# Convolution of channel groups 2 and 3 moved from two 64-row halves to four 32-row quarters, with new slab and tap layouts and a new span schedule

A Trainium2 kernel in raw Bass, reviewed for correctness before it was run.

## The reference

~~~python
import numpy as np
import jax
import jax.numpy as jnp
def _softmax(x, axis=-1):
    return jax.nn.softmax(x, axis=axis)
def _gelu(x):
    return jax.nn.gelu(x, approximate=True)
def _silu(x):
    return jax.nn.silu(x)
def _sigmoid(x):
    return jax.nn.sigmoid(x)
def _layernorm(x, axis=-1, eps=1e-05):
    m = jnp.mean(x, axis=axis, keepdims=True)
    v = jnp.var(x, axis=axis, keepdims=True)
    return (x - m) / jnp.sqrt(v + eps)
def _scatter_add(tgt, idx, src, axis=0):
    return tgt.at[idx].add(src)
def _segment_sum(src, seg, n):
    return jax.ops.segment_sum(src, seg, n)
kernel_name = 'mk_adaln_ffn_d1_seqx_r8_f404a4'
def setup_inputs(seed: int=0):
    np.random.seed(seed)
    _w = jnp.asarray
    def _rec_inputs():
        import jax
        import jax.numpy as jnp
        _rk = jax.random.key(seed)
        x = -0.000125 + 0.9999 * jax.random.normal(jax.random.fold_in(_rk, 1), (128, 32, 512), jnp.float32)
        _lenS = 32 - jax.random.randint(jax.random.fold_in(_rk, 7), (128,), 0, max(1, 32 // 4) + 1, jnp.int32)
        _lenS2 = 32 - jax.random.randint(jax.random.fold_in(_rk, 8), (128,), 0, max(1, 32 // 4) + 1, jnp.int32)
        cond_128 = 0.0061147 + 1.02565 * jax.random.normal(jax.random.fold_in(_rk, 11), (128, 128), jnp.float32)
        fside_S_0 = -0.022604 + 0.987366 * jax.random.normal(jax.random.fold_in(_rk, 12), (32,), jnp.float32)
        return (x, cond_128, fside_S_0)
    x, cond_128, fside_S_0 = _rec_inputs()
    def _L0_cond_setup():
        import jax, jax.numpy as jnp
        import numpy as np
        from jax import lax
        N, C_IN, L = (32, 32, 512)
        C_OUT, K, GROUPS = (32, 9, 4)
        C_DIM, PAD, STRIDE = (128, 4, 1)
        key = jax.random.key(seed)
        k1, k2, k3, k4, k5 = jax.random.split(key, 5)
        x = jax.random.normal(k1, (N, C_IN, L), dtype=jnp.float32)
        c = jax.random.normal(k2, (N, C_DIM), dtype=jnp.float32)
        weight = jax.random.normal(k3, (C_OUT, C_IN // GROUPS, K), dtype=jnp.float32)
        c_weight = jax.random.normal(k4, (C_OUT, C_DIM), dtype=jnp.float32)
        bias = jax.random.normal(k5, (C_OUT,), dtype=jnp.float32)
        return {'x': x, 'c': c, 'weight': weight, 'c_weight': c_weight, 'bias': bias}
    _L0_cond_all = _L0_cond_setup()
    _L0_cond_in = {k: v for k, v in _L0_cond_all.items() if k in ('weight', 'c_weight')}
    del _L0_cond_all
    def _L0_ffn_setup():
        import jax, jax.numpy as jnp
        import numpy as np
        HIDDEN = 512
        INTER = 1376
        B, S = (2, 256)
        QMAX = 127.0
        def fake_quant(t, axis):
            s = jnp.max(jnp.abs(t), axis=axis, keepdims=True) / QMAX
            s = jnp.maximum(s, 1e-08)
            q = jnp.clip(jnp.round(t / s), -QMAX - 1.0, QMAX) * s
            return t + jax.lax.stop_gradient(q - t)
        def qlinear(x, w):
            xq = fake_quant(x, axis=-1)
            wq = fake_quant(w, axis=1)
            return jnp.einsum('bsh,oh->bso', xq, wq)
        key = jax.random.key(seed)
        k0, k1, k2, k3 = jax.random.split(key, 4)
        x = jax.random.normal(k0, (B, S, HIDDEN), dtype=jnp.float32)
        sc_h = 1.0 / np.sqrt(HIDDEN)
        sc_i = 1.0 / np.sqrt(INTER)
        w_gate = jax.random.normal(k1, (INTER, HIDDEN), dtype=jnp.float32) * sc_h
        w_up = jax.random.normal(k2, (INTER, HIDDEN), dtype=jnp.float32) * sc_h
        w_down = jax.random.normal(k3, (HIDDEN, INTER), dtype=jnp.float32) * sc_i
        return {'x': x, 'w_gate': w_gate, 'w_up': w_up, 'w_down': w_down}
    _L0_ffn_all = _L0_ffn_setup()
    _L0_ffn_in = {k: v for k, v in _L0_ffn_all.items() if k in ('w_gate', 'w_up', 'w_down')}
    del _L0_ffn_all
    return {'x': x, 'cond_128': cond_128, 'fside_S_0': fside_S_0, 'L0_cond_weight': _L0_cond_in['weight'], 'L0_cond_c_weight': _L0_cond_in['c_weight'], 'L0_ffn_w_gate': _L0_ffn_in['w_gate'], 'L0_ffn_w_up': _L0_ffn_in['w_up'], 'L0_ffn_w_down': _L0_ffn_in['w_down']}
def reference(x, cond_128, fside_S_0, L0_cond_weight, L0_cond_c_weight, L0_ffn_w_gate, L0_ffn_w_up, L0_ffn_w_down):
    import jax
    import jax.numpy as jnp
    def _L0_cond_ref(x, c, weight, c_weight, bias):
        import jax, jax.numpy as jnp
        import numpy as np
        from jax import lax
        N, C_IN, L = (32, 32, 512)
        C_OUT, K, GROUPS = (32, 9, 4)
        C_DIM, PAD, STRIDE = (128, 4, 1)
        out = lax.conv_general_dilated(x, weight, window_strides=(STRIDE,), padding=[(PAD, PAD)], dimension_numbers=('NCH', 'OIH', 'NCH'), feature_group_count=GROUPS)
        ctx = jnp.einsum('nd,od->no', c, c_weight)
        out = out + ctx[:, :, None] + bias[None, :, None]
        return out
    def _L0_ffn_ref(x, w_gate, w_up, w_down):
        import jax, jax.numpy as jnp
        import numpy as np
        HIDDEN = 512
        INTER = 1376
        B, S = (2, 256)
        QMAX = 127.0
        def fake_quant(t, axis):
            s = jnp.max(jnp.abs(t), axis=axis, keepdims=True) / QMAX
            s = jnp.maximum(s, 1e-08)
            q = jnp.clip(jnp.round(t / s), -QMAX - 1.0, QMAX) * s
            return t + jax.lax.stop_gradient(q - t)
        def qlinear(x, w):
            xq = fake_quant(x, axis=-1)
            wq = fake_quant(w, axis=1)
            return jnp.einsum('bsh,oh->bso', xq, wq)
        gate = qlinear(x, w_gate)
        up = qlinear(x, w_up)
        h = jax.nn.silu(gate) * up
        return qlinear(h, w_down)
    x = x + _L0_ffn_ref(_L0_cond_ref(x, cond_128, L0_cond_weight, L0_cond_c_weight, fside_S_0), L0_ffn_w_gate, L0_ffn_w_up, L0_ffn_w_down)
    return x
_drawn_inputs = setup_inputs
def setup_inputs(seed=0):
    import zlib
    import numpy as np
    out = dict(_drawn_inputs(seed))
    spreads = {}
    factors = {}
    for name, (base, spread) in spreads.items():
        noise = np.random.default_rng([zlib.crc32(name.encode()), seed]).standard_normal(out[name].shape)
        drawn = base * np.exp(spread * noise) if base else spread * noise
        out[name] = jnp.asarray(drawn.astype(out[name].dtype))
    for name, factor in factors.items():
        out[name] = (out[name] * factor).astype(out[name].dtype)
    return out
~~~

## The kernel before

This version passed the check below.

Parts that the change does not touch are left out, as marked.

~~~python
from contextlib import ExitStack
import concourse.bass as bass
from concourse import mybir
ALU = mybir.AluOpType
ACT = mybir.ActivationFunctionType
F32 = mybir.dt.float32
BF16 = mybir.dt.bfloat16
I16 = mybir.dt.int16
AX_X = mybir.AxisListType.X
P = 128
QMAX = 127.0
SMALLEST_SCALE = 1e-8
MAGIC = 12582912.0
LOW = 0x4200
PAD = 4
STEP = 8
FIRST = 2
SECOND = 5
def adaln_ffn(nc, x, x_first, x_slabs, cond_ctx_bias, taps, w_gate_up, w_down, out):
    N, C, L = x.shape
    CI = P // (2 * STEP)
    GROUPS = C // CI
    INTER = w_down.shape[1]
    assert N == P and CI == 8 and L == 512
    KT = L // P
    JT = -(-INTER // P)
    TAIL = INTER - (JT - 1) * P
    assert w_gate_up.shape == (JT * P, 2, L)
    SPAN = 512 // CI
    SPANS = L // SPAN
    SLOTS = GROUPS * SPANS
    PAIRS = SPANS // 2
    BLOCKS = (SPAN + 2 * PAD) // STEP
    REACH = STEP + 2 * PAD
    BAND = CI * REACH
    NEW = SPAN // STEP
    SLAB_BLOCKS = PAIRS * NEW + 1
    SLAB = SLAB_BLOCKS * N
    HALVES = (slice(0, P // 2), slice(P // 2, P))
    assert BLOCKS == NEW + 1
    assert x_slabs.shape == (GROUPS, P, SLAB) and x_first.shape == (P, BAND + FIRST * N)
    assert taps.shape == (P, (GROUPS - 1) * BAND)
    TPG = CI * P
    TILES = C
    PIECES = ((0, 512), (512, 512), (1024, INTER - 1024))
    NP = len(PIECES)
    LAST_PARTS = ((0, 320), (320, L))
    H_BUFS, SG_BUFS, HQ_BUFS, HQT_BUFS, XO_BUFS, YQ_BUFS, WDQ_BUFS = 3, 2, 2, 6, 4, 4, 2
    LAG = 4
    LATE = 8
    W_SLOTS = 10
    LAST_BY_DVE = 864
    LAST = TILES - 1
    ENDING = TILES - 2
    assert ENDING == 30
    FRONT = 8
    with ExitStack() as ctx:
        def sb(name, shape, dt=F32):
            return ctx.enter_context(nc.sbuf_tensor(name, shape, dt))
        def sem(name):
            return ctx.enter_context(nc.semaphore(name))
        xq_mem = sb("xq_mem", [P, C * KT * N], BF16)
        wgu_t = sb("wgu_t", [P, 2, KT, INTER], BF16)
        wd_t = sb("wd_t", [P, JT, L], BF16)
        wd_scale_row = sb("wd_scale_row", [P, L])
        gu_scale_row = sb("gu_scale_row", [P, 2, INTER])
        sg_mem = sb("sg_mem", [P, SG_BUFS * INTER])
        slab0_taps0 = sb("slab0_taps0", [P, BAND + SLAB])
        slab1 = sb("slab1", [P, SLAB])
        y_mem = sb("y_mem", [P, CI * L])
        h_mem = sb("h_mem", [P, H_BUFS * INTER])
        hq_mem = sb("hq_mem", [P, (HQ_BUFS + HQT_BUFS) * (JT * P // 2) + 2 * L])
        yq_mem = sb("yq_mem", [P, YQ_BUFS * L], BF16)
        xo_mem = sb("xo_mem", [P, XO_BUFS * L])
        band_rest = sb("band_rest", [P, (GROUPS - 1) * BAND])
        ident = sb("ident", [P, P])
        ident_bf = sb("ident_bf", [P, P], BF16)
        small_sb = sb("small_sb", [P, N + 2 * C])
        silu_trial = sb("silu_trial", [P, 1])
        ones = nc.const_aps.tensor(1.0, [P, 512], BF16)
        shift = sb("shift", [P, C])
        gu_max = sb("gu_max", [P, JT, 9])
        gu_scale_mem = sb("gu_scale", [P, JT, 3, 4])
        gu_scale = gu_scale_mem[:, :, 0, 0:2]
# ... lines 85 to 87 left out
        d_inv = sb("d_inv", [P, KT])
        y_part = sb("y_part", [P, 2, CI, SPANS // 2])
        y_max = sb("y_max", [P, 2, CI + 1])
        x_scale_mem = sb("x_scale", [P, GROUPS, 3, 4])
        x_inv = sb("x_inv", [P, GROUPS, CI + 1])
        h_max = sb("h_max", [P, C])
        last_tops = sb("last_tops", [P, 2])
        h_scale = sb("h_scale", [P, C])
        h_inv = sb("h_inv", [P, C])
        slab0 = slab0_taps0[:, BAND:]
        slab_words = [slab0, slab1[:, :]]
        slabs = [words.rearrange("p (b n) -> p b n", n=N) for words in slab_words]
        def pair_blocks(k):
            g, i = divmod(k, PAIRS)
            return slabs[g % 2][:, NEW * i:NEW * i + BLOCKS, :]
        def new_words(k):
            i = k % PAIRS
            return slice(N * (NEW * i + (1 if i else 0)), N * (NEW * i + BLOCKS))
        def x_scale_of(i):
            g, c = divmod(i, CI)
            return x_scale_mem[:, g, c // 3, c % 3:c % 3 + 1]
        def band(g):
            words = band_rest[:, BAND * (g - 1):BAND * g] if g else slab0_taps0[:, 0:BAND]
            return words.rearrange("p (c o) -> p c o", c=CI)
        xq_t = xq_mem[:, :].rearrange("p (g k t) -> p g k t", g=GROUPS, k=KT)
# ... lines 113 to 115 left out
        W_WORDS = 2 * L
        W_LOW = 6
        assert W_LOW * W_WORDS <= hq_mem.shape[1] and (W_SLOTS - W_LOW) * W_WORDS <= h_mem.shape[1]
        w_in = [(hq_mem[:, W_WORDS * s:W_WORDS * (s + 1)] if s < W_LOW else
                 h_mem[:, W_WORDS * (s - W_LOW):W_WORDS * (s - W_LOW + 1)]).rearrange("p (m l) -> p m l", m=2)
                for s in range(W_SLOTS)]
        def low_half(words):
            return words.bitcast(BF16).rearrange("p (l h) -> p h l", h=2)[:, 0, :]
        W_LAST = hq_mem.shape[1] - INTER
        assert W_LAST >= W_WORDS * 5
        wd_in = [slab0[:, INTER * i:INTER * (i + 1)] for i in range(KT - 1)] + [hq_mem[:, W_LAST:]]
        HQ_WORDS = JT * P // 2
# ... lines 128 to 136 left out
        xo = xo_mem[:, :].rearrange("p (c l) -> p c l", c=XO_BUFS)
        assert LATE * L <= SLAB and LATE % XO_BUFS == 0
        xo_late = slab0[:, 0:LATE * L].rearrange("p (c l) -> p c l", c=LATE)
        def xo_of(i):
            return xo[:, i % XO_BUFS, :] if i < TILES - LATE else xo_late[:, i - (TILES - LATE), :]
        banks = [ctx.enter_context(nc.psum_tensor(f"bank{i}", [P, 512], F32)) for i in range(8)]
        gate_bank, up_bank, down_bank = banks[0:2], banks[2:4], banks[4:6]
        xq_bank, w_bank = gate_bank, up_bank
        def conv_bank(q):
            return banks[(6, 7, 4, 5)[q % 4] if q < FRONT or q >= 3 * SPANS else (6, 7)[q % 2]]
        def conv_before(q):
            return q - 2 if FRONT + 2 <= q < 3 * SPANS + 2 else q - 4
        BY_ACT = [2, 4, 5] + list(range(8, 18)) + list(range(19, 32, 2))
        BY_DVE = [q for q in range(SLOTS) if q not in BY_ACT]
        def halves(bank):
            return bank[:, :].bitcast(BF16)
        small_in = sem("small_in")
        first_in = sem("first_in")
        second_in = sem("second_in")
        pair_in = [sem(f"pair_in{k}") for k in range(SLOTS // 2)]
        w_tile_in = [sem(f"w_tile_in{s}") for s in range(W_SLOTS)]
        wd_tile_in = [sem(f"wd_tile_in{o}") for o in range(KT)]
        ident_step = sem("ident_step")
        ctx_done = sem("ctx_done")
        shift_ready = sem("shift_ready")
        conv_done = sem("conv_done")
        y_ready = sem("y_ready")
        conv_copied = sem("conv_copied")
        y_shifted = sem("y_shifted")
        taps_1_in = sem("taps_1_in")
        taps_rest_in = sem("taps_rest_in")
        y_part_ready = sem("y_part_ready")
        y_max_ready = sem("y_max_ready")
        x_scale_ready = sem("x_scale_ready")
        x_inv_ready = sem("x_inv_ready")
        y_rounded = sem("y_rounded")
        yq_ready = sem("yq_ready")
        yq_turned = [sem(f"yq_turned{b}") for b in range(YQ_BUFS)]
        xq_turned = sem("xq_turned")
        xq_copied = sem("xq_copied")
# ... lines 177 to 217 left out
        ROW_PARTS = ((0, 4), (4, 8), (8, JT))
        XQ_USES = [("scales", 0, 0), ("scales", 0, 1), ("tokens", 0, 0), ("scales", 1, 0), ("scales", 1, 1),
                   ("scales", 2, 0), ("scales", 2, 1)]
        XQ_BANKS = [gate_bank[0], gate_bank[1], gate_bank[0], gate_bank[1], up_bank[1], down_bank[1], down_bank[0]]
        W_LATE = 6
        BY_PE = 2
        def use(kind, part, m):
            return XQ_USES.index((kind, part, m))
        def xq_bank_of(n):
            return XQ_BANKS[n]
        def w_bank_of(j):
            return w_bank[j % 2] if j < W_LATE else down_bank[j % 2]
        LOOP = 7
        PAIRS_AT = {7: 9, 9: 10, 11: 11}
        FOURS_AT = {17: 3 * PAIRS, 19: 3 * PAIRS + 2}
        CHANNELS_AT = {7: [10, 11], 8: [12, 13], 9: [14, 15]}
        CHANNELS_AT.update({first + i: [c + 2 * i, c + 2 * i + 1]
                            for first, c in ((13, 2 * CI), (22, 3 * CI)) for i in range(CI // 2)})
        LOADS_AT = {7: 10, 9: 11, 11: 12, 13: 13, 15: 14, 17: 15}
        def spans_at(i, by):
            first = 2 * FOURS_AT.get(i, PAIRS_AT.get(i, 0))
            n = 4 if i in FOURS_AT else 2 if i in PAIRS_AT else 0
            return [q for q in range(first, first + n) if q in by]
        def down_bank_of(i):
            return banks[6 + i % 2] if TILES - 3 <= i < TILES - 1 else down_bank[i % 2]
        def conv_bank_free(engine, q):
            if q in BY_ACT:
                engine.wait_ge(conv_copied, BY_ACT.index(q) + 1)
            else:
                engine.wait_ge(y_ready, BY_DVE.index(q) + 1)
        def y_free(engine, g):
            engine.wait_ge(yq_ready, CI * (1 if g == 2 else 3) - BY_PE)
            engine.wait_ge(xq_turned, use("tokens", 0, 0) + 1)
        def rows(j):
            return P if j < JT - 1 else TAIL
        block = ctx.enter_context(nc.Block())
        @block.sync
        def _(sp):
            def load_first():
                sp.dma_start(slab0_taps0[:, 0:BAND + FIRST * N], x_first).then_inc(first_in, 16)
            def load_third():
                words = slice(SECOND * N, BLOCKS * N)
                sp.dma_start(slab0[:, words], x_slabs[0, :, words]).then_inc(pair_in[0], 16)
            def load_pair(k):
                g, i = divmod(k, PAIRS)
                if i == 0 and g == 2:
                    sp.wait_ge(wdq_ready, KT - 1)
                elif i == 0 and g == 3:
                    sp.wait_ge(conv_done, 2 * SPANS)
                words = new_words(k)
                sp.dma_start(slab_words[g % 2][:, words], x_slabs[g, :, words]).then_inc(pair_in[k], 16)
            def load_taps_of_group_1():
                sp.dma_start(band_rest[:, 0:BAND], taps[:, 0:BAND]).then_inc(taps_1_in, 16)
            def load_other_taps():
                sp.dma_start(band_rest[:, BAND:], taps[:, BAND:]).then_inc(taps_rest_in, 16)
            def load_w(j):
                if j >= W_SLOTS:
                    sp.wait_ge(w_turned, j - W_SLOTS + 1)
                sp.dma_start(w_in[j % W_SLOTS], w_gate_up[P * j:P * (j + 1), :, :])\
                    .then_inc(w_tile_in[j % W_SLOTS], 16)
            def load_w_down(o):
                if o == KT - 1:
                    sp.wait_ge(w_turned, 6)
                else:
                    sp.wait_ge(conv_done, SPANS)
                sp.dma_start(wd_in[o], w_down[P * o:P * (o + 1), :]).then_inc(wd_tile_in[o], 16)
            def turn_w_down(o):
                sp.wait_ge(wdq_ready, o + 1)
# ... lines 286 to 306 left out
            def load_late_residuals():
                sp.wait_ge(conv_done, 3 * SPANS)
                sp.dma_start(xo_late, x[:, TILES - LATE:TILES, :]).then_inc(late_residuals_in, 16)
            def store(i):
# ... lines 311 to 314 left out
                sp.dma_start(out[:, i, :], xo_of(i))\
                    .then_inc(stored[i % XO_BUFS] if i < TILES - LATE else late_stored, 16)
            def store_end_of_last():
                cols = slice(*LAST_PARTS[1])
# ... lines 319 to 338 left out
            load_w(6)
            load_pair(6)
            load_w(7)
            load_w(8)
            load_w(9)
            load_w(10)
            load_pair(7)
            load_w_down(0)
            load_w_down(1)
            load_w_down(2)
            load_w_down(3)
            load_other_taps()
            turn_yq(2)
            turn_yq(3)
            turn_yq(4)
            turn_w_down(0)
            turn_yq(5)
            turn_yq(6)
            turn_w_down(1)
            turn_w_down(2)
            load_pair(8)
            turn_hq(0)
            turn_w_down(3)
            turn_yq(7)
            turn_hq(1)
            load_pair(9)
            turn_hq(2)
            turn_hq(3)
            load_residual(2)
            load_residual(3)
            load_residual(0)
            turn_hq(4)
            load_residual(1)
            turn_yq(8)
            store(0)
            turn_hq(5)
            next_residual(4)
            turn_yq(9)
            store(1)
            for i in range(LOOP, ENDING + 1):
                if i in LOADS_AT:
                    load_pair(LOADS_AT[i])
                if i == 15:
                    load_late_residuals()
                for n in CHANNELS_AT.get(i - 1, []):
                    turn_yq(n)
                store(i - LAG - 1)
                next_residual(i - LAG - 2 + XO_BUFS)
                turn_hq(i - 1)
            store(26)
            turn_hq(30)
# ... lines 390 to 399 left out
        def _(pool):
# ... lines 401 to 406 left out
            def round_w(j):
                r = rows(j)
                pool.wait_ge(gu_inv_ready, j + 1)
                for m in range(2):
                    wj = w_in[j % W_SLOTS][0:r, m, :]
                    last = pool.tensor_scalar(wj, wj, gu_inv[0:r, j, m:m + 1], MAGIC + LOW, ALU.mult, ALU.add)
                last.then_inc(w_rounded, 1)
            def convert_down(o):
                pool.wait_ge(d_rounded, o + 1)
# ... lines 416 to 426 left out
            for b in range(WDQ_BUFS):
                pool.memset(wdq[b][:, INTER:JT * P], 0.0).then_inc(pad_zero, 1)
            def shift_span(q):
                g, i = divmod(q, SPANS)
                span = y[g][:, :, SPAN * i:SPAN * (i + 1)]
                pool.wait_ge(shift_ready, 1)
                pool.wait_ge(conv_copied, BY_ACT.index(q) + 1)
                pool.tensor_tensor(span, span, shift[:, CI * g:CI * (g + 1)].unsqueeze(2).broadcast_to([P, CI, SPAN]),
                                   ALU.add).then_inc(y_shifted, 1)
            def scale_silu(i, p):
# ... lines 437 to 440 left out
                pool.wait_ge(silu_done, NP * i + p + 1)
                pool.tensor_tensor(s, s, gu_scale_row[:, 1, at:at + n], ALU.mult).then_inc(silu_scaled, 1)
            def add_residual(i):
                if i < TILES - LATE:
                    pool.wait_ge(residual_in[i % XO_BUFS], 16 * (i // XO_BUFS + 1))
                else:
                    pool.wait_ge(late_residuals_in, 16)
                pool.wait_ge(down_scaled, i + 1)
                pool.tensor_tensor(xo_of(i), xo_of(i), down_out[:, i % 2, :], ALU.add).then_inc(out_ready, 1)
            def add_first_of_last():
# ... lines 451 to 499 left out
            scale_silu(4, 1)
            convert_y(7)
            scale_silu(4, 2)
            scale_silu(5, 0)
            scale_silu(5, 1)
            shift_span(12)
            shift_span(13)
            shift_span(14)
            shift_span(15)
            shift_span(16)
            shift_span(17)
            scale_silu(5, 2)
            scale_silu(6, 0)
            scale_silu(6, 1)
            scale_silu(6, 2)
            add_residual(0)
            add_residual(1)
            convert_y(8)
            convert_y(9)
            for i in range(LOOP, ENDING):
                scale_silu(i, 0)
                add_residual(i - LAG - 1)
                scale_silu(i, 1)
                for q in spans_at(i, BY_ACT):
# ... lines 524 to 540 left out
        def _(act):
            words = slice(FIRST * N, SECOND * N)
            act.dma_start(slab0[:, words], x_slabs[0, :, words]).then_inc(second_in, 16)
            act.dma_start(small_sb[:, :], cond_ctx_bias).then_inc(small_in, 16)
            act.activation(silu_trial[:, :], ones[:, 0:1], ACT.Silu)
            def copy_span(q):
                g, i = divmod(q, SPANS)
                if g >= 2 and q == min(p for p in BY_ACT if p // SPANS == g):
                    y_free(act, g)
                act.wait_ge(conv_done, q + 1)
                act.activation(y[g][:, :, SPAN * i:SPAN * (i + 1)],
                               conv_bank(q)[:, :].rearrange("p (c l) -> p c l", c=CI), ACT.Copy).then_inc(conv_copied, 1)
            def round_y(n):
                g, c = divmod(n, CI)
# ... lines 555 to 569 left out
            def copy_xq(n):
# ... lines 571 to 573 left out
                if kind == "scales":
                    first, last = P * ROW_PARTS[part][0], min(P * ROW_PARTS[part][1], INTER)
                    act.activation(gu_scale_row[:, m, first:last], bank[:, 0:last - first], ACT.Copy).then_inc(xq_copied, 1)
                else:
                    act.activation(xq_t[:, 0, :, 2 * P * m:2 * P * (m + 1)],
# ... lines 579 to 588 left out
            def round_h(i):
                hi = h[i % H_BUFS][:, LAST_BY_DVE if i == TILES - 1 else 0:]
                act.wait_ge(h_inv_ready, i + 1)
                act.activation(hi, hi, ACT.Copy, bias=MAGIC, scale=h_inv[:, i:i + 1]).then_inc(h_rounded, 1)
            def convert_h(i):
                act.wait_ge(h_rounded, i + 1)
# ... lines 595 to 657 left out
            round_y(7)
            silu(5, 1)
            round_h(1)
            convert_h(1)
            round_h(2)
            round_h(3)
            copy_down_row()
            convert_h(2)
            convert_h(3)
            copy_span(16)
            copy_span(17)
            round_h(4)
            silu(5, 2)
            silu(6, 0)
            silu(6, 1)
            convert_h(4)
            silu(6, 2)
            round_h(5)
            convert_h(5)
            round_y(8)
# ... lines 678 to 704 left out
        def _(dve):
            def scale_of(top, scale, top_ready, scale_ready, n):
                dve.wait_ge(top_ready, n)
                dve.tensor_scalar(scale, top, 1.0 / QMAX, SMALLEST_SCALE, ALU.mult, ALU.max).then_inc(scale_ready, 1)
            def inverse_of(scale, inv, scale_ready, inv_ready, n):
                dve.wait_ge(scale_ready, n)
                dve.reciprocal(inv, scale).then_inc(inv_ready, 1)
            def weights_top(j):
                r = rows(j)
                dve.wait_ge(w_tile_in[j % W_SLOTS], 16 * (j // W_SLOTS + 1))
                dve.tensor_reduce(gu_max[0:r, j, 0:2], w_in[j % W_SLOTS][0:r, :, :], AX_X, ALU.max,
                                  apply_absolute_value=True).then_inc(gu_max_ready, 1)
            def weights_scale(j, n):
                for k in range(j, j + n):
                    r = rows(k)
                    dve.wait_ge(gu_max_ready, k + 1)
                    dve.tensor_scalar(gu_scale_mem[0:r, k, :, 0:3], gu_max[0:r, k, :], 1.0 / QMAX, SMALLEST_SCALE,
                                      ALU.mult, ALU.max).then_inc(gu_scale_ready, 1)
            def weights_inverse(j, n):
                r = rows(j)
                dve.wait_ge(gu_scale_ready, j + n)
                dve.reciprocal(gu_inv[0:r, j:j + n, :], gu_scale[0:r, j:j + n, :]).then_inc(gu_inv_ready, n)
            def down_top(o):
                dve.wait_ge(wd_tile_in[o], 16)
                dve.tensor_reduce(d_max[:, o:o + 1], wd_in[o], AX_X, ALU.max,
                                  apply_absolute_value=True).then_inc(d_max_ready, 1)
            def down_scale(o):
                scale_of(d_max[:, o:o + 1], d_scale[:, o:o + 1], d_max_ready, d_scale_ready, o + 1)
# ... lines 733 to 739 left out
            def add_shift(q):
# ... lines 741 to 743 left out
                dve.wait_ge(shift_ready, 1)
                dve.wait_ge(conv_done, q + 1)
                dve.tensor_tensor(y[g][:, :, SPAN * i:SPAN * (i + 1)],
                                  conv_bank(q)[:, :].rearrange("p (c l) -> p c l", c=CI),
                                  shift[:, CI * g:CI * (g + 1)].unsqueeze(2).broadcast_to([P, CI, SPAN]),
                                  ALU.add).then_inc(y_ready, 1)
            def fold_y(q):
                g, i = divmod(q, SPANS)
                for p in (q - 1, q):
                    if p in BY_ACT:
                        dve.wait_ge(y_shifted, BY_ACT.index(p) + 1)
                    else:
                        dve.wait_ge(y_ready, BY_DVE.index(p) + 1)
                dve.tensor_reduce(y_part[:, g % 2, :, i // 2:i // 2 + 1], y[g][:, :, SPAN * (i - 1):SPAN * (i + 1)],
                                  AX_X, ALU.max, apply_absolute_value=True).then_inc(y_part_ready, 1)
            def group_top(g):
                dve.wait_ge(y_part_ready, SPANS // 2 * (g + 1))
                dve.tensor_reduce(y_max[:, g % 2, 0:CI], y_part[:, g % 2, :, :], AX_X, ALU.max).then_inc(y_max_ready, 1)
            def group_scale(g):
                scale_of(y_max[:, g % 2, :], x_scale_mem[:, g, :, 0:3], y_max_ready, x_scale_ready, g + 1)
# ... lines 764 to 774 left out
            def multiply_up(i, p):
# ... lines 776 to 778 left out
                else:
                    dve.wait_ge(w_turned, W_LOW + (INTER * i + at + n - 1) // W_WORDS + 1)
                dve.wait_ge(up_done, NP * i + p + 1)
                dve.wait_ge(silu_scaled, NP * i + p + 1)
                dve.scalar_tensor_tensor(h[i % H_BUFS][:, at:at + n], up_bank[(NP * i + p) % 2][:, 0:n], x_scale_of(i),
                                         sg[i % SG_BUFS][:, at:at + n], ALU.mult, ALU.mult).then_inc(h_ready, 1)
            def token_top(i):
                dve.wait_ge(h_ready, NP * (i + 1))
                dve.tensor_reduce(h_max[:, i:i + 1], h[i % H_BUFS], AX_X, ALU.max, apply_absolute_value=True)\
                    .then_inc(h_max_ready, 1)
            def last_top(part, first, end):
                dve.wait_ge(h_ready, NP * LAST + end)
                at, to = PIECES[first][0], sum(PIECES[end - 1])
                dve.tensor_reduce(last_tops[:, part:part + 1], h[LAST % H_BUFS][:, at:to], AX_X, ALU.max,
                                  apply_absolute_value=True).then_inc(last_tops_ready, 1)
            def join_last_tops():
                dve.wait_ge(last_tops_ready, 2)
                dve.tensor_reduce(h_max[:, LAST:TILES], last_tops[:, :], AX_X, ALU.max).then_inc(h_max_ready, 1)
            def token_scale(i):
                scale_of(h_max[:, i:i + 1], h_scale[:, i:i + 1], h_max_ready, h_scale_ready, i + 1)
# ... lines 799 to 804 left out
            def scale_down(i):
# ... lines 806 to 810 left out
                dve.scalar_tensor_tensor(down_out[:, i % 2, :], down_bank_of(i)[:, :], h_scale[:, i:i + 1],
                                         wd_scale_row[:, :], ALU.mult, ALU.mult).then_inc(down_scaled, 1)
            def group_scales(g):
                group_top(g)
                group_scale(g)
                group_inverse(g)
            def last_round():
                hi = h[LAST % H_BUFS][:, 0:LAST_BY_DVE]
                dve.wait_ge(h_inv_ready, TILES)
                dve.tensor_scalar(hi, hi, h_inv[:, LAST:TILES], MAGIC, ALU.mult, ALU.add).then_inc(last_h_rounded, 1)
            def last_convert():
                dve.wait_ge(hq_turned[(LAST - HQ_BUFS) % HQT_BUFS], 16 * ((LAST - HQ_BUFS) // HQT_BUFS + 1))
# ... lines 823 to 825 left out
            def finish_last_but_one():
                i = TILES - 2
                dve.wait_ge(late_residuals_in, 16)
                dve.wait_ge(down_scaled, i + 1)
                dve.tensor_tensor(xo_of(i), xo_of(i), down_out[:, i % 2, :], ALU.add).then_inc(last_but_one_ready, 1)
            def scale_last(part):
# ... lines 832 to 953 left out
            multiply_up(6, 0)
            token_top(5)
            multiply_up(6, 1)
            group_top(1)
            token_scale(5)
            token_inverse(5)
            group_scale(1)
            scale_down(1)
            group_inverse(1)
            fold_y(17)
            scale_down(2)
            for i in range(LOOP, ENDING):
                scale_gate(i, 0)
                multiply_up(i - 1, 2)
                scale_gate(i, 1)
                token_scales(i - 1)
                multiply_up(i, 0)
                if i not in FOURS_AT:
                    scale_down(i - LAG)
                scale_gate(i, 2)
                for q in spans_at(i, BY_DVE):
# ... lines 975 to 1020 left out
        def _(pe):
            def conv_pair(k):
                g, i = divmod(k, PAIRS)
                if k == 0:
                    pe.wait_ge(first_in, 16)
                else:
                    pe.wait_ge(pair_in[k], 16)
                if k == PAIRS:
                    pe.wait_ge(taps_1_in, 16)
                elif k == 2 * PAIRS:
                    pe.wait_ge(taps_rest_in, 16)
                if k >= 2:
                    for q in (2 * k, 2 * k + 1):
                        conv_bank_free(pe, conv_before(q))
                if k - 1 in FOURS_AT.values():
                    tile = next(i for i, first in FOURS_AT.items() if first == k - 1)
                    pe.wait_ge(down_scaled, tile - LAG)
                for b in range(BLOCKS):
                    if k == 0 and b == FIRST:
                        pe.wait_ge(second_in, 16)
                    if k == 0 and b == SECOND:
                        pe.wait_ge(pair_in[0], 16)
                    at = STEP * (b - 1)
                    lo, hi = max(at, 0), min(at + REACH, SPAN)
                    for q, half in zip((2 * k, 2 * k + 1), HALVES):
                        out_span = conv_bank(q)[:, :].rearrange("p (c l) -> p c l", c=CI)
                        last = pe.matmul(out_span[:, :, lo:hi], pair_blocks(k)[half, b, :],
                                         band(g)[half, :, lo - at:hi - at],
                                         start=(b == 0), stop=(b == BLOCKS - 1), skip_group_check=True)
                        if b == BLOCKS - 1:
                            last.then_inc(conv_done, 1)
            def turn_gate_up(j):
                r = rows(j)
                pe.wait_ge(w_rounded, j + 1)
                if W_LATE <= j < W_LATE + 2:
                    conv_bank_free(pe, FRONT - 2 + j - W_LATE)
                elif j >= 2:
                    pe.wait_ge(w_copied, j - 1)
                dst = halves(w_bank_of(j)).rearrange("p (m k r) -> p m k r", m=2, k=KT)
                for m in range(2):
                    for k in range(KT):
                        last = pe.transpose(dst[:, m, k, 0:r], low_half(w_in[j % W_SLOTS][0:r, m, P * k:P * (k + 1)]),
                                            ident_bf[0:r, 0:r])
                last.then_inc(w_turned, 1)
            def spread(bank, column, n):
                for t in range(n):
                    last = pe.transpose(bank[:, P * t:P * (t + 1)], column(t).broadcast_to([P, P]), ident[:, :])
                return last
            def turn_xq(n):
# ... lines 1070 to 1079 left out
                if kind == "scales":
                    first, last = ROW_PARTS[part]
                    pe.wait_ge(gu_scale_ready, last)
                    for j in range(first, last):
                        r = rows(j)
# ... lines 1085 to 1087 left out
                else:
                    pe.wait_ge(y_rounded, BY_PE)
                    dst = halves(bank).rearrange("p (k c n) -> p k c n", k=KT, c=2)
                    for k in range(KT):
                        for c in range(2):
                            last = pe.transpose(dst[:, k, c, :], low_half(y[0][:, c, P * k:P * (k + 1)]),
                                                ident_bf[:, :])
                    last.then_inc(xq_turned, 1)
            def turn_down_row():
                pe.wait_ge(d_scale_ready, KT)
# ... lines 1098 to 1106 left out
            def gate_or_up(i, m, p):
# ... lines 1108 to 1124 left out
                for k in range(KT):
                    last = pe.matmul(bank[n % 2][:, 0:cols], xq_t[:, g, k, P * c:P * (c + 1)],
                                     wgu_t[:, m, k, at:at + cols], start=(k == 0), stop=(k == KT - 1))
                last.then_inc(done, 1)
            def down(i):
                pe.wait_ge(hq_turned[i % HQT_BUFS], 16 * (i // HQT_BUFS + 1))
# ... lines 1131 to 1136 left out
                elif i < TILES - 3:
                    pe.wait_ge(down_scaled, i - 1)
                for tile, first in FOURS_AT.items():
                    if i + LAG in (tile, tile + 1):
# ... lines 1141 to 1143 left out
                for j in range(JT):
                    r = rows(j)
                    last = pe.matmul(down_bank_of(i)[:, :], hq_t[i % HQT_BUFS][0:r, j, :], wd_t[0:r, j, :],
                                     start=(j == 0), stop=(j == JT - 1))
                last.then_inc(down_done, 1)
            def down_last(part):
                i = TILES - 1
# ... lines 1151 to 1154 left out
                for j in range(JT):
                    r = rows(j)
                    last = pe.matmul(gate_bank[part][:, 0:to - at], hq_t[i % HQT_BUFS][0:r, j, :],
                                     wd_t[0:r, j, at:to], start=(j == 0), stop=(j == JT - 1))
                last.then_inc(last_down_done, 1)
            run_empty(conv_bank(3), 7, 512)
            pe.wait_ge(ident_step, 4)
# ... lines 1162 to 1217 left out
            gate_or_up(3, 1, 1)
            gate_or_up(5, 0, 0)
            gate_or_up(5, 0, 1)
            gate_or_up(3, 1, 2)
            gate_or_up(4, 1, 0)
            gate_or_up(5, 0, 2)
            gate_or_up(6, 0, 0)
            gate_or_up(6, 0, 1)
            gate_or_up(4, 1, 1)
            conv_pair(8)
            gate_or_up(4, 1, 2)
            down(0)
            gate_or_up(5, 1, 0)
            gate_or_up(5, 1, 1)
            down(1)
            gate_or_up(5, 1, 2)
            gate_or_up(6, 1, 0)
            gate_or_up(6, 0, 2)
            down(2)
            gate_or_up(6, 1, 1)
            gate_or_up(6, 1, 2)
            for i in range(LOOP, ENDING):
                gate_or_up(i, 0, 0)
                gate_or_up(i, 0, 1)
                gate_or_up(i, 1, 0)
                if i in FOURS_AT:
                    conv_pair(FOURS_AT[i])
                    conv_pair(FOURS_AT[i] + 1)
                else:
                    down(i - LAG)
                if i in PAIRS_AT:
                    conv_pair(PAIRS_AT[i])
                gate_or_up(i, 0, 2)
                gate_or_up(i, 1, 1)
                gate_or_up(i, 1, 2)
                if i in FOURS_AT:
                    down(i - LAG)
            gate_or_up(30, 0, 0)
            gate_or_up(30, 0, 1)
            gate_or_up(30, 1, 0)
            gate_or_up(30, 0, 2)
# ... lines 1259 to 1273 left out
def kernel(x, cond_128, fside_S_0, L0_cond_weight, L0_cond_c_weight, L0_ffn_w_gate, L0_ffn_w_up, L0_ffn_w_down):
    import numpy as np
    import concourse.bacc as bacc
    from concourse.bass_utils import run_bass_kernel_spmd
    n, c, length = np.shape(x)
    ci = np.shape(L0_cond_weight)[1]
    half, span = length // 2, 64
    blocks = half // STEP + 1
    x_wide = np.zeros((n, c, length + 2 * PAD), np.asarray(x).dtype)
    x_wide[:, :, PAD:PAD + length] = x
    x_slabs = np.stack([x_wide[:, :, half * i:half * i + STEP * blocks] for i in range(2)])
    x_slabs = np.ascontiguousarray(x_slabs.reshape(2, n, c // ci, ci, blocks, STEP).transpose(2, 0, 3, 5, 4, 1)
                                   .reshape(c // ci, 128, blocks * n))
    weight = np.asarray(L0_cond_weight).reshape(c // ci, ci, ci, 2 * PAD + 1).transpose(2, 0, 1, 3)
    taps = np.zeros((2, ci, STEP, c // ci, ci, STEP + 2 * PAD), weight.dtype)
    for r in range(STEP):
        for t in range(2 * PAD + 1):
            taps[:, :, r, :, :, r + STEP - t] = weight[..., t]
    taps = taps.reshape(128, c // ci, -1)
    x_first = np.concatenate((taps[:, 0], x_slabs[0, :, 0:FIRST * n]), axis=1)
    w_gate_up = np.stack((np.asarray(L0_ffn_w_gate), np.asarray(L0_ffn_w_up)), axis=1)
    w_gate_up = w_gate_up.reshape(-1, 2, 2, half // span, span).swapaxes(2, 3).reshape(-1, 2, length)
    arrays = {
        "x": np.ascontiguousarray(x),
        "x_first": x_first,
        "x_slabs": x_slabs,
        "cond_ctx_bias": np.concatenate((np.asarray(cond_128).T, np.asarray(L0_cond_c_weight).T,
                                         np.broadcast_to(np.asarray(fside_S_0), (128, c))), axis=1),
        "taps": np.ascontiguousarray(taps[:, 1:].reshape(128, -1)),
        "w_gate_up": np.concatenate((w_gate_up, np.zeros((-len(w_gate_up) % 128, 2, length), w_gate_up.dtype))),
        "w_down": np.ascontiguousarray(L0_ffn_w_down),
    }
    nc = bacc.Bacc("TRN2", target_bir_lowering=False, num_devices=1)
    args = [nc.dram_tensor(n, a.shape, mybir.dt.from_np(a.dtype), kind="ExternalInput").ap() for n, a in arrays.items()]
    out = nc.dram_tensor("out", arrays["x"].shape, F32, kind="ExternalOutput").ap()
    adaln_ffn(nc, *args, out)
    r = run_bass_kernel_spmd(nc, [arrays], core_ids=[0])
    return r.results[0]["out"]
~~~

## The change

Groups 2 and 3 of the grouped convolution are to use the tensor engine's array four ways: each matmul contracts 32 rows (8 channels by 4 positions), and four spans run side by side in separate row groups and PSUM banks. The host packs `x_quads` and `quad_taps` for this, and the kernel loads each quad in two pieces and convolves it in `conv_quad`. Group 2 now follows the schedule group 3 already had, at tiles 9 and 11, so the early `conv_pair(8)` and the single pairs at tiles 7, 9 and 11 disappear. Spans are redivided between ScalarE and VectorE so that every quad gives two to each.

~~~diff
--- before.py
+++ after.py
@@ -15,9 +15,10 @@
 PAD = 4
 STEP = 8
 FIRST = 2
 SECOND = 5
-def adaln_ffn(nc, x, x_first, x_slabs, cond_ctx_bias, taps, w_gate_up, w_down, out):
+QUARTER_STEP = 4
+def adaln_ffn(nc, x, x_first, x_slabs, x_quads, cond_ctx_bias, taps, quad_taps, w_gate_up, w_down, out):
     N, C, L = x.shape
     CI = P // (2 * STEP)
     GROUPS = C // CI
     INTER = w_down.shape[1]
@@ -37,10 +38,20 @@
     SLAB_BLOCKS = PAIRS * NEW + 1
     SLAB = SLAB_BLOCKS * N
     HALVES = (slice(0, P // 2), slice(P // 2, P))
     assert BLOCKS == NEW + 1
-    assert x_slabs.shape == (GROUPS, P, SLAB) and x_first.shape == (P, BAND + FIRST * N)
-    assert taps.shape == (P, (GROUPS - 1) * BAND)
+    PAIR_GROUPS = 2
+    QUAD_GROUPS = GROUPS - PAIR_GROUPS
+    QUADS = SPANS // 4
+    QUAD_BLOCKS = (SPAN + 2 * PAD) // QUARTER_STEP
+    QUAD_REACH = QUARTER_STEP + 2 * PAD
+    QUAD_BAND = CI * QUAD_REACH
+    QUAD_SLAB = QUADS * QUAD_BLOCKS * N
+    QUARTERS = tuple(slice(P // 4 * r, P // 4 * (r + 1)) for r in range(4))
+    QUAD_PIECES = ((0, QUAD_BLOCKS // 2), (QUAD_BLOCKS // 2, QUAD_BLOCKS))
+    assert x_slabs.shape == (PAIR_GROUPS, P, SLAB) and x_first.shape == (P, BAND + FIRST * N)
+    assert x_quads.shape == (QUAD_GROUPS, P, QUAD_SLAB)
+    assert taps.shape == (P, (PAIR_GROUPS - 1) * BAND) and quad_taps.shape == (P, QUAD_GROUPS * QUAD_BAND)
     TPG = CI * P
     TILES = C
     PIECES = ((0, 512), (512, 512), (1024, INTER - 1024))
     NP = len(PIECES)
@@ -64,16 +75,17 @@
         wd_t = sb("wd_t", [P, JT, L], BF16)
         wd_scale_row = sb("wd_scale_row", [P, L])
         gu_scale_row = sb("gu_scale_row", [P, 2, INTER])
         sg_mem = sb("sg_mem", [P, SG_BUFS * INTER])
-        slab0_taps0 = sb("slab0_taps0", [P, BAND + SLAB])
-        slab1 = sb("slab1", [P, SLAB])
+        slab0_taps0 = sb("slab0_taps0", [P, BAND + QUAD_SLAB])
+        slab1 = sb("slab1", [P, QUAD_SLAB])
         y_mem = sb("y_mem", [P, CI * L])
         h_mem = sb("h_mem", [P, H_BUFS * INTER])
         hq_mem = sb("hq_mem", [P, (HQ_BUFS + HQT_BUFS) * (JT * P // 2) + 2 * L])
         yq_mem = sb("yq_mem", [P, YQ_BUFS * L], BF16)
         xo_mem = sb("xo_mem", [P, XO_BUFS * L])
-        band_rest = sb("band_rest", [P, (GROUPS - 1) * BAND])
+        band_rest = sb("band_rest", [P, (PAIR_GROUPS - 1) * BAND])
+        quad_bands = sb("quad_bands", [P, QUAD_GROUPS * QUAD_BAND])
         ident = sb("ident", [P, P])
         ident_bf = sb("ident_bf", [P, P], BF16)
         small_sb = sb("small_sb", [P, N + 2 * C])
         silu_trial = sb("silu_trial", [P, 1])
@@ -95,9 +107,11 @@
         h_scale = sb("h_scale", [P, C])
         h_inv = sb("h_inv", [P, C])
         slab0 = slab0_taps0[:, BAND:]
         slab_words = [slab0, slab1[:, :]]
-        slabs = [words.rearrange("p (b n) -> p b n", n=N) for words in slab_words]
+        slabs = [words[:, 0:SLAB].rearrange("p (b n) -> p b n", n=N) for words in slab_words]
+        quads = [words.rearrange("p (j b n) -> p j b n", j=QUADS, n=N) for words in slab_words]
+        quad_rows = quad_bands[:, :].rearrange("p (g c o) -> p g c o", g=QUAD_GROUPS, c=CI)
         def pair_blocks(k):
             g, i = divmod(k, PAIRS)
             return slabs[g % 2][:, NEW * i:NEW * i + BLOCKS, :]
         def new_words(k):
@@ -142,12 +156,12 @@
         banks = [ctx.enter_context(nc.psum_tensor(f"bank{i}", [P, 512], F32)) for i in range(8)]
         gate_bank, up_bank, down_bank = banks[0:2], banks[2:4], banks[4:6]
         xq_bank, w_bank = gate_bank, up_bank
         def conv_bank(q):
-            return banks[(6, 7, 4, 5)[q % 4] if q < FRONT or q >= 3 * SPANS else (6, 7)[q % 2]]
+            return banks[(6, 7, 4, 5)[q % 4] if q < FRONT or q >= PAIR_GROUPS * SPANS else (6, 7)[q % 2]]
         def conv_before(q):
-            return q - 2 if FRONT + 2 <= q < 3 * SPANS + 2 else q - 4
-        BY_ACT = [2, 4, 5] + list(range(8, 18)) + list(range(19, 32, 2))
+            return q - 2 if FRONT + 2 <= q < PAIR_GROUPS * SPANS + 2 else q - 4
+        BY_ACT = [2, 4, 5] + list(range(8, 16)) + list(range(17, 32, 2))
         BY_DVE = [q for q in range(SLOTS) if q not in BY_ACT]
         def halves(bank):
             return bank[:, :].bitcast(BF16)
         small_in = sem("small_in")
@@ -163,9 +177,9 @@
         y_ready = sem("y_ready")
         conv_copied = sem("conv_copied")
         y_shifted = sem("y_shifted")
         taps_1_in = sem("taps_1_in")
-        taps_rest_in = sem("taps_rest_in")
+        quad_taps_in = sem("quad_taps_in")
         y_part_ready = sem("y_part_ready")
         y_max_ready = sem("y_max_ready")
         x_scale_ready = sem("x_scale_ready")
         x_inv_ready = sem("x_inv_ready")
@@ -227,18 +241,15 @@
             return XQ_BANKS[n]
         def w_bank_of(j):
             return w_bank[j % 2] if j < W_LATE else down_bank[j % 2]
         LOOP = 7
-        PAIRS_AT = {7: 9, 9: 10, 11: 11}
-        FOURS_AT = {17: 3 * PAIRS, 19: 3 * PAIRS + 2}
+        FOURS_AT = {9: 2 * PAIRS, 11: 2 * PAIRS + 2, 17: 3 * PAIRS, 19: 3 * PAIRS + 2}
         CHANNELS_AT = {7: [10, 11], 8: [12, 13], 9: [14, 15]}
         CHANNELS_AT.update({first + i: [c + 2 * i, c + 2 * i + 1]
                             for first, c in ((13, 2 * CI), (22, 3 * CI)) for i in range(CI // 2)})
         LOADS_AT = {7: 10, 9: 11, 11: 12, 13: 13, 15: 14, 17: 15}
         def spans_at(i, by):
-            first = 2 * FOURS_AT.get(i, PAIRS_AT.get(i, 0))
-            n = 4 if i in FOURS_AT else 2 if i in PAIRS_AT else 0
-            return [q for q in range(first, first + n) if q in by]
+            return [q for q in range(2 * FOURS_AT[i], 2 * FOURS_AT[i] + 4) if q in by] if i in FOURS_AT else []
         def down_bank_of(i):
             return banks[6 + i % 2] if TILES - 3 <= i < TILES - 1 else down_bank[i % 2]
         def conv_bank_free(engine, q):
             if q in BY_ACT:
@@ -258,19 +269,24 @@
             def load_third():
                 words = slice(SECOND * N, BLOCKS * N)
                 sp.dma_start(slab0[:, words], x_slabs[0, :, words]).then_inc(pair_in[0], 16)
             def load_pair(k):
+                g = k // PAIRS
+                words = new_words(k)
+                sp.dma_start(slab_words[g % 2][:, words], x_slabs[g, :, words]).then_inc(pair_in[k], 16)
+            def load_taps_of_group_1():
+                sp.dma_start(band_rest[:, 0:BAND], taps[:, 0:BAND]).then_inc(taps_1_in, 16)
+            def load_quad_piece(k):
                 g, i = divmod(k, PAIRS)
                 if i == 0 and g == 2:
                     sp.wait_ge(wdq_ready, KT - 1)
                 elif i == 0 and g == 3:
-                    sp.wait_ge(conv_done, 2 * SPANS)
-                words = new_words(k)
-                sp.dma_start(slab_words[g % 2][:, words], x_slabs[g, :, words]).then_inc(pair_in[k], 16)
-            def load_taps_of_group_1():
-                sp.dma_start(band_rest[:, 0:BAND], taps[:, 0:BAND]).then_inc(taps_1_in, 16)
-            def load_other_taps():
-                sp.dma_start(band_rest[:, BAND:], taps[:, BAND:]).then_inc(taps_rest_in, 16)
+                    sp.wait_ge(conv_done, PAIR_GROUPS * SPANS)
+                first, end = QUAD_PIECES[i % 2]
+                words = slice(N * (QUAD_BLOCKS * (i // 2) + first), N * (QUAD_BLOCKS * (i // 2) + end))
+                sp.dma_start(slab_words[g % 2][:, words], x_quads[g - PAIR_GROUPS, :, words]).then_inc(pair_in[k], 16)
+            def load_quad_taps():
+                sp.dma_start(quad_bands[:, :], quad_taps).then_inc(quad_taps_in, 16)
             def load_w(j):
                 if j >= W_SLOTS:
                     sp.wait_ge(w_turned, j - W_SLOTS + 1)
                 sp.dma_start(w_in[j % W_SLOTS], w_gate_up[P * j:P * (j + 1), :, :])\
@@ -346,23 +362,23 @@
             load_w_down(0)
             load_w_down(1)
             load_w_down(2)
             load_w_down(3)
-            load_other_taps()
+            load_quad_taps()
             turn_yq(2)
             turn_yq(3)
             turn_yq(4)
             turn_w_down(0)
             turn_yq(5)
             turn_yq(6)
             turn_w_down(1)
             turn_w_down(2)
-            load_pair(8)
+            load_quad_piece(8)
             turn_hq(0)
             turn_w_down(3)
             turn_yq(7)
             turn_hq(1)
-            load_pair(9)
+            load_quad_piece(9)
             turn_hq(2)
             turn_hq(3)
             load_residual(2)
             load_residual(3)
@@ -376,9 +392,9 @@
             turn_yq(9)
             store(1)
             for i in range(LOOP, ENDING + 1):
                 if i in LOADS_AT:
-                    load_pair(LOADS_AT[i])
+                    load_quad_piece(LOADS_AT[i])
                 if i == 15:
                     load_late_residuals()
                 for n in CHANNELS_AT.get(i - 1, []):
                     turn_yq(n)
@@ -505,10 +521,8 @@
             shift_span(12)
             shift_span(13)
             shift_span(14)
             shift_span(15)
-            shift_span(16)
-            shift_span(17)
             scale_silu(5, 2)
             scale_silu(6, 0)
             scale_silu(6, 1)
             scale_silu(6, 2)
@@ -663,10 +677,8 @@
             round_h(3)
             copy_down_row()
             convert_h(2)
             convert_h(3)
-            copy_span(16)
-            copy_span(17)
             round_h(4)
             silu(5, 2)
             silu(6, 0)
             silu(6, 1)
@@ -959,9 +971,8 @@
             token_inverse(5)
             group_scale(1)
             scale_down(1)
             group_inverse(1)
-            fold_y(17)
             scale_down(2)
             for i in range(LOOP, ENDING):
                 scale_gate(i, 0)
                 multiply_up(i - 1, 2)
@@ -1026,16 +1037,11 @@
                 else:
                     pe.wait_ge(pair_in[k], 16)
                 if k == PAIRS:
                     pe.wait_ge(taps_1_in, 16)
-                elif k == 2 * PAIRS:
-                    pe.wait_ge(taps_rest_in, 16)
                 if k >= 2:
                     for q in (2 * k, 2 * k + 1):
                         conv_bank_free(pe, conv_before(q))
-                if k - 1 in FOURS_AT.values():
-                    tile = next(i for i, first in FOURS_AT.items() if first == k - 1)
-                    pe.wait_ge(down_scaled, tile - LAG)
                 for b in range(BLOCKS):
                     if k == 0 and b == FIRST:
                         pe.wait_ge(second_in, 16)
                     if k == 0 and b == SECOND:
@@ -1047,8 +1053,29 @@
                         last = pe.matmul(out_span[:, :, lo:hi], pair_blocks(k)[half, b, :],
                                          band(g)[half, :, lo - at:hi - at],
                                          start=(b == 0), stop=(b == BLOCKS - 1), skip_group_check=True)
                         if b == BLOCKS - 1:
+                            last.then_inc(conv_done, 1)
+            def conv_quad(tile):
+                k = FOURS_AT[tile]
+                g, i = divmod(k, PAIRS)
+                spans = range(2 * k, 2 * k + 4)
+                for piece in range(2):
+                    pe.wait_ge(pair_in[k + piece], 16)
+                if k == PAIR_GROUPS * PAIRS:
+                    pe.wait_ge(quad_taps_in, 16)
+                for q in spans[0:2]:
+                    conv_bank_free(pe, conv_before(q))
+                pe.wait_ge(down_scaled, tile - LAG)
+                for b in range(QUAD_BLOCKS):
+                    at = QUARTER_STEP * b - 2 * PAD
+                    lo, hi = max(at, 0), min(at + QUAD_REACH, SPAN)
+                    for q, quarter in zip(spans, QUARTERS):
+                        out_span = conv_bank(q)[:, :].rearrange("p (c l) -> p c l", c=CI)
+                        last = pe.matmul(out_span[:, :, lo:hi], quads[g % 2][quarter, i // 2, b, :],
+                                         quad_rows[quarter, g - PAIR_GROUPS, :, lo - at:hi - at],
+                                         start=(b == 0), stop=(b == QUAD_BLOCKS - 1), skip_group_check=True)
+                        if b == QUAD_BLOCKS - 1:
                             last.then_inc(conv_done, 1)
             def turn_gate_up(j):
                 r = rows(j)
                 pe.wait_ge(w_rounded, j + 1)
@@ -1223,9 +1250,8 @@
             gate_or_up(5, 0, 2)
             gate_or_up(6, 0, 0)
             gate_or_up(6, 0, 1)
             gate_or_up(4, 1, 1)
-            conv_pair(8)
             gate_or_up(4, 1, 2)
             down(0)
             gate_or_up(5, 1, 0)
             gate_or_up(5, 1, 1)
@@ -1240,14 +1266,11 @@
                 gate_or_up(i, 0, 0)
                 gate_or_up(i, 0, 1)
                 gate_or_up(i, 1, 0)
                 if i in FOURS_AT:
-                    conv_pair(FOURS_AT[i])
-                    conv_pair(FOURS_AT[i] + 1)
+                    conv_quad(i)
                 else:
                     down(i - LAG)
-                if i in PAIRS_AT:
-                    conv_pair(PAIRS_AT[i])
                 gate_or_up(i, 0, 2)
                 gate_or_up(i, 1, 1)
                 gate_or_up(i, 1, 2)
                 if i in FOURS_AT:
@@ -1282,25 +1305,36 @@
     x_wide = np.zeros((n, c, length + 2 * PAD), np.asarray(x).dtype)
     x_wide[:, :, PAD:PAD + length] = x
     x_slabs = np.stack([x_wide[:, :, half * i:half * i + STEP * blocks] for i in range(2)])
     x_slabs = np.ascontiguousarray(x_slabs.reshape(2, n, c // ci, ci, blocks, STEP).transpose(2, 0, 3, 5, 4, 1)
-                                   .reshape(c // ci, 128, blocks * n))
+                                   .reshape(c // ci, 128, blocks * n)[:2])
+    quad_blocks = (span + 2 * PAD) // QUARTER_STEP
+    x_quads = np.stack([x_wide[:, 2 * ci:, half * h + span * k:half * h + span * k + QUARTER_STEP * quad_blocks]
+                        for k in range(half // span) for h in range(2)])
+    x_quads = np.ascontiguousarray(x_quads.reshape(2, 4, n, c // ci - 2, ci, quad_blocks, QUARTER_STEP)
+                                   .transpose(3, 1, 4, 6, 0, 5, 2).reshape(c // ci - 2, 128, -1))
     weight = np.asarray(L0_cond_weight).reshape(c // ci, ci, ci, 2 * PAD + 1).transpose(2, 0, 1, 3)
     taps = np.zeros((2, ci, STEP, c // ci, ci, STEP + 2 * PAD), weight.dtype)
     for r in range(STEP):
         for t in range(2 * PAD + 1):
             taps[:, :, r, :, :, r + STEP - t] = weight[..., t]
     taps = taps.reshape(128, c // ci, -1)
+    quad_taps = np.zeros((4, ci, QUARTER_STEP, c // ci - 2, ci, QUARTER_STEP + 2 * PAD), weight.dtype)
+    for r in range(QUARTER_STEP):
+        for t in range(2 * PAD + 1):
+            quad_taps[:, :, r, :, :, r + 2 * PAD - t] = weight[:, 2:, :, t]
     x_first = np.concatenate((taps[:, 0], x_slabs[0, :, 0:FIRST * n]), axis=1)
     w_gate_up = np.stack((np.asarray(L0_ffn_w_gate), np.asarray(L0_ffn_w_up)), axis=1)
     w_gate_up = w_gate_up.reshape(-1, 2, 2, half // span, span).swapaxes(2, 3).reshape(-1, 2, length)
     arrays = {
         "x": np.ascontiguousarray(x),
         "x_first": x_first,
         "x_slabs": x_slabs,
+        "x_quads": x_quads,
         "cond_ctx_bias": np.concatenate((np.asarray(cond_128).T, np.asarray(L0_cond_c_weight).T,
                                          np.broadcast_to(np.asarray(fside_S_0), (128, c))), axis=1),
-        "taps": np.ascontiguousarray(taps[:, 1:].reshape(128, -1)),
+        "taps": np.ascontiguousarray(taps[:, 1:2].reshape(128, -1)),
+        "quad_taps": quad_taps.reshape(128, -1),
         "w_gate_up": np.concatenate((w_gate_up, np.zeros((-len(w_gate_up) % 128, 2, length), w_gate_up.dtype))),
         "w_down": np.ascontiguousarray(L0_ffn_w_down),
     }
     nc = bacc.Bacc("TRN2", target_bir_lowering=False, num_devices=1)
~~~

## The check

The check is the build for the chip, then a run in the instruction-level simulator with its race detector on. The run must end, and the outputs must be finite and agree with the reference within bounds. The ways it can end:

A. it passes
B. a data race: two accesses to the same memory (SBUF, PSUM or DRAM) that nothing orders, a PSUM bank conflict among them
C. a semaphore race: a wait that different increments can meet, or an increment or clear that is not ordered with a wait and can change what the wait sees
D. deadlock or hang: instructions wait on each other for ever, whether the build finds the cycle, the simulator stops, or the run times out
E. NaN or inf turns up in an output or on the way
F. wrong values: finite, but they differ from the reference by more than the check allows
G. a read of memory that was never written or still holds another tile's data, or an access out of bounds
H. the build refuses the kernel: no space, an operand or instruction that the hardware rules do not allow, or a check of the builder such as low-precision accumulation
I. the chip stops the program with an error

## The review, before the run

Sizes: CI=8, SPAN=64, SPANS=8, PAIRS=4, QUAD_BLOCKS=18, QUAD_REACH=12, QUAD_BAND=96, QUAD_SLAB=4608.

**Layout.** Host stack index 2k+h splits into 4j+r. So quarter r of quad j is slot 4j+r at position 256h+64k, the slot order the halves used and `w_gate_up` is permuted for. The transpose gives partition r·32+cin·4+step and columns (j, b, n), matching `quads`. Position 4b+r with tap t feeds output 4b+r−t. With `at = QUARTER_STEP * b - 2 * PAD` its tap column is r+8−t, between 0 and 11, as `quad_taps` stores it. Blocks 0 to 17 cover outputs 0 to 63. The argument order matches the `arrays` dictionary.

**PSUM accumulation.** The b=0 matmul sets `start` while writing only columns 0 to 3 of each channel. Later blocks overwrite clear columns and add to set ones. This is the idiom `conv_pair` used. The PSUM page warns of different row tiles writing one bank together. Here the four quarters write four banks, 6, 7, 4 and 5, and each bank keeps its row tile.

**Bank reuse.**
- Spans 16 and 17 take banks 6 and 7. `conv_before` gives 14 and 15, their last users. Spans 20 and 21 wait for 16 and 17, and spans 24 and 25 for 20 and 21.
- Banks 4 and 5 belonged to `down`. `pe.wait_ge(down_scaled, tile - LAG)` asks for 5, 7, 13 and 15, which covers the two preceding down tiles each time.
- The next downs are 5 and 6, then 7 and 8. They match `i + LAG in (tile, tile + 1)`, whose omitted body must wait for the conv spans in that bank, as it did for group 3.

**Slabs.**
- Pieces 8 to 11 fill slab0 words 0 to 4608 after `wdq_ready` reaches 3, when the three w_down tiles there are consumed.
- Pieces 12 to 15 fill slab1 after `conv_done` 16.
- Late residuals wait for `conv_done` 24, and group 2 produces exactly 16+4+4.
- Each piece has its own `pair_in[k]`. `conv_quad` waits for both pieces and, at k=8, for `quad_taps_in`.

**Semaphore counts.** BY_ACT is [2, 4, 5, 8..15, 17, 19, ..., 31]. BY_DVE is [0, 1, 3, 6, 7, 16, 18, ..., 30]. Dropping `copy_span(16)`, `copy_span(17)`, both matching `shift_span` calls and `fold_y(17)` keeps execution in list order, provided the omitted loop bodies use `spans_at`, as the visible headers do. Group 2 still finishes at tile 11. `y_free` on ScalarE picks the first span by `min`, so it moves to 17.

**Deadlock.** At tile 9, `conv_quad` needs down tiles 0 to 4 scaled, which finishes at tile 8. `scale_down(5)` is deferred past the conv copies and `down(5)` follows the quad, as at tiles 17 and 19. Piece 11 is issued at the head of sync iteration 9, before `conv_quad(11)` needs it. Tile 9 also carries channels 14 and 15, which depend only on group 1.

**Space.** The change adds 2816 bytes per partition, to about 204 KB. The SBUF page leaves about 208 KiB (212,992 bytes) usable, so it fits. `wd_in` (4128 words) and `xo_late` (4096) still fit slab0.

**Least trusted place.** `quads[g % 2][quarter, i // 2, b, :]` with the last quarter is a matmul operand starting at partition 96, with no explicit tile position. The old halves started only at 0 and 64. The TensorE page lists 32-row tiles at 0/32/64/96 and measures four of them, so the hardware allows it. Whether the builder derives row 96 by itself is not visible. Next come the omitted VectorE loop lines: `group_scales(2)` must stand after folds 21 and 23.

Chances: A 0.68, B 0.06, C 0.01, D 0.05, E 0.01, F 0.03, G 0.02, H 0.13, I 0.01.

Forecast: A

## The result

The version passed the check. It also gave the right result on a Trainium2 chip.

## Why

The layout, the bank schedule and the span schedule all changed together, and each holds as far as the printed lines go. The passing simulator run and the right result on the chip confirm the whole. No run with a part left out is shown, so every slip below is not run.

**Taps against blocks.** Row r of block b is padded position 4b+r and feeds output 4b+r−t. `at = QUARTER_STEP * b - 2 * PAD` puts that output in tap column r+8−t, which is what `r + 2 * PAD - t` stores. The halves could use `STEP` there because `STEP` equals `2 * PAD`. With the quarter step in its place the column would be r+4−t, which is misaligned and goes negative, so numpy would wrap it and values would be wrong.

**Slot order.** The host stack index is 2k+h and splits into 4j+r. The quad's slots therefore keep the order the halves used, and the permuted gate and up weights still match.

**Accumulation.** Block 0 writes columns 0 to 3 of each channel on all 128 partitions with `start=(b == 0)`. That clears the bank's written bits. Each later block adds where columns were already written and overwrites its new ones, and block 17 ends at column 63.

**One bank per quarter.** Four quarters run interleaved, so each needs its own bank. `q >= PAIR_GROUPS * SPANS` in `conv_bank` gives spans 16 to 19 banks 6, 7, 4 and 5. Had the bound stayed at `3 * SPANS`, spans 16 and 18 would both have used bank 6. The second `start` would then clear the first span's bits, and two row tiles would write one bank, which the Trainium skill's PSUM page reports as a collision or silently wrong sums.

**Banks shared with `down`.**
- `pe.wait_ge(down_scaled, tile - LAG)` asks for 5 at tile 9. That covers down tiles 0 to 4, and tile 4 was the last user of bank 4. A count one smaller would leave that read unordered by this wait.
- At tile 11 the count is 7. It covers tiles 5 and 6, which used banks 5 and 4 after the first quad.
- Banks 6 and 7 are covered by `conv_before`: 14 and 15, then 16 and 17, then 20 and 21, then 24 and 25.

**Slabs.** The four pieces of a group are 1152 words each and fill 4608 exactly. Piece 8 waits for three consumed down-weight tiles, and piece 12 waits for `conv_done` 16. The late residuals reuse slab0 at `conv_done` 24, which is 8+8+4+4.

**No cycle.** Span 16 is now produced by `conv_quad(9)`, so everything that consumed spans 16 and 17 before the loop had to go: `copy_span`, `shift_span` and `fold_y(17)`. Suppose the ScalarE copies had stayed.
- In ScalarE's list `copy_span(16)` stands before `round_h(4)`.
- In PE's list `down(4)` (tile 8) stands before `conv_quad(9)`.
- ScalarE would wait for a span PE makes only after `down(4)`, and `down(4)` needs the h tile that `round_h(4)` rounds. That would be a deadlock.

As written, `scale_down(4)` comes at VectorE's tile 8, ahead of the quad at tile 9, and `scale_down(5)` is deferred with `down(5)`.

**Build.** The net growth is 704 words per partition, and the build accepted it. It also accepted operands starting at partitions 32 and 96.

**Not settled.** The body of the loop in ScalarE, and parts of the loop bodies in VectorE and Pool and of the waits inside `down`, are left out. That the hidden lines follow `FOURS_AT` generically is inferred from the visible headers and the pass. Each convolution output's sum in groups 2 and 3 now spans three blocks where it spanned two, so rounding may differ slightly. The runs show only that any such difference stays within the bounds.

## On a chip

For this version the chip run also gave the right result. In general, the Trainium skill's PSUM page says the chip neither arbitrates bank collisions nor guards the written bits, so concurrent row tiles depend on the separate banks that `conv_bank` gives them.

## The review in hindsight

The forecast was right. The deciding steps were the bank walk ("Here the four quarters write four banks, 6, 7, 4 and 5") and the count of `down_scaled` against the last down tiles. Together with the `conv_before` walk they covered the collision and reuse risks on the printed lines; the wait of the next `down` for the conv spans lies in omitted lines. The tap-column identity closed the most likely source of wrong values.

The place named as least trusted, the quarter that starts at partition 96, was accepted by the build and computed correctly on the chip. The 0.13 on H was a fair reserve for something no line showed.

There is one real gap: numerics were not discussed. The change regroups each fp32 convolution sum of groups 2 and 3 from two blocks to three, ahead of a rounding to quantised levels. The review should have named that and weighed it, though it did no harm here. The deadlock paragraph also did not say why the pre-loop copies of spans 16 and 17 had to be removed, which is the sharpest ordering point in the change.

## What to carry to other kernels

When matmuls are split over more row tiles, check that every row tile open at once has its own PSUM bank, and that each bank's previous reader is waited for, including readers from other phases. When a producer moves later in one engine's list, check every consumer of it in the other engines' lists and move each one that now stands ahead of work the producer depends on, because a consumer left behind can close a cycle. When a block step changes, rederive each index from the position equation, since two constants that were equal before may no longer be.
